# A change to a kernel

A Trainium2 kernel in raw Bass. Each change is traced through the code before it is run; then its result is given, and at the end why.

## The inputs

From the reference program:

~~~python
kernel_name = 'mk_early_fusion_d1_tok_img1024_r4_3e199c'
~~~

The reference program's inputs, by name, type and shape:

~~~text
x: float32 [32, 3, 96, 96]
txt: float32 [32, 128, 256]
L0_tok_W_lin: float32 [256, 768]
L0_tok_b_lin: float32 [256]
L0_tok_class_token: float32 [1, 1, 256]
L0_tok_position_embeddings: float32 [1, 37, 256]
L0_attn_Wq: float32 [256, 256]
L0_attn_bq: float32 [256]
L0_attn_Wk: float32 [256, 256]
L0_attn_bk: float32 [256]
L0_attn_Wv: float32 [256, 256]
L0_attn_bv: float32 [256]
L0_attn_Wp: float32 [256, 256]
L0_attn_bp: float32 [256]
L0_ffn_norm_weight: float32 [256]
L0_ffn_router_w: float32 [8, 256]
L0_ffn_router_b: float32 [8]
L0_ffn_fc1_w: float32 [8, 1024, 256]
L0_ffn_fc1_b: float32 [8, 1024]
L0_ffn_fc2_w: float32 [8, 256, 1024]
L0_ffn_fc2_b: float32 [8, 256]
~~~

## The kernel

This version passes the check below. Parts that the changes do not touch are left out, as marked.

~~~python
from contextlib import ExitStack
import numpy as np
import concourse.bass as bass
from concourse import mybir
F32 = mybir.dt.float32
F32R = mybir.dt.float32r
BF16 = mybir.dt.bfloat16
U32 = mybir.dt.uint32
I32 = mybir.dt.int32
ALU = mybir.AluOpType
ACT = mybir.ActivationFunctionType
AX = mybir.AxisListType
B, CH, IMG, PATCH = 32, 3, 96, 16
# ... lines 14 to 17 left out
T = 1 + NP + NTXT
NH, HD = 16, 16
HC = 128 // HD
STEP = 4
TPAD = 168
S = TPAD // STEP * (STEP - 1)
TE = T + 1
NE, FF = 8, 1024
NTOK = B * T
CAP = NTOK // NE
EPS = 1e-5
NEG = -1e30
MROW = 96
KF = F // 128
KD = D // 128
KFF = FF // 128
GB = 3
NG = -(-B // GB)
SEG = 128 // NE
SEGT = NTOK // SEG
A = 110
NA = CAP // A
NK = SEGT // A
NCOL = NK * NE * SEG
# ... lines 42 to 48 stand in the diff
NT = NPAIR * RT
HROWS = 112
PAIR = 2 * T
PADC = PAIR + 4
BIG0 = T - 128
SMALL = 65
SK = 28
XP = ((0, 1), (1, 4), (4, NG))
HP = ((0, 1), (1, 3), (3, 6), (6, NPAIR))
CF = {}
CB = {}
def _columns():
    f32, bf = {}, {}
    f32["ident"] = np.eye(128)
    ones = np.zeros((128, 2, 32))
    ones[:, 0, :HD] = 1.0
    ones[:, 1, HD:] = 1.0
    f32["ones_eo"] = ones.reshape(128, 64)
    p = np.arange(128)
    f32["same_expert"] = (p[:, None] // SEG == p[None, :] // SEG) * 1.0
    f32["earlier_seg"] = ((p[:, None] // SEG == p[None, :] // SEG) & (p[:, None] < p[None, :])) * 1.0
    f32["row"] = p[:, None] * 1.0
# ... lines 71 to 76 stand in the diff
    bf["ident_b"] = np.eye(128)
    bf["mask_big"] = np.tile(m[BIG0:, SK:], (1, 4))
    ms = np.zeros((128, NH * SK))
    ms[:BIG0] = np.tile(m[:BIG0, :SK], (1, NH))
    bf["mask_small"] = ms
    mt = np.zeros((128, 2, TE))
    mt[:S, :, :T] = m.T[:, None, :]
    mt = mt.reshape(128, 2 * TE)
    bf["mask_keys"] = mt
    bf["iota"] = np.broadcast_to(np.arange(A), (128, A))
    k, _, s = np.meshgrid(np.arange(NK), np.arange(NE), np.arange(SEG), indexing="ij")
    bf["tile_no"] = np.broadcast_to((s * NK + k).reshape(1, NCOL), (128, NCOL))
    return f32, bf
def constants():
    out = []
    for cols, table, dt in zip(_columns(), (CF, CB), (np.dtype("float32"), np.dtype("bfloat16"))):
        at = 0
        for name, a in cols.items():
            table[name] = (at, at + a.shape[1])
            at += a.shape[1]
        out.append(np.concatenate([np.asarray(a, np.float32) for a in cols.values()], axis=1).astype(dt))
    return out
def build(nc, xT, wl, h0, addrows, clsrows, minus, watt, vecs, rowv, w1, w2, b2, const_f, const_b, out):
    ctx = ExitStack()
    with ctx:
        def sb(name, shape, dt=F32):
            return ctx.enter_context(nc.sbuf_tensor(name, shape, dt))
        def sem(name):
            return ctx.enter_context(nc.semaphore(name))
        xn_rows = nc.dram_tensor("xn_rows", (NTOK, D), F32, kind="Internal").ap()
        cf = sb("cf", [128, const_f.shape[1]])
        cb = sb("cb", [128, const_b.shape[1]], BF16)
        def kf(name):
            return cf[:, CF[name][0]:CF[name][1]]
        def kb(name):
            return cb[:, CB[name][0]:CB[name][1]]
        ident, ident_b = kf("ident"), kb("ident_b")
        ones_eo = kf("ones_eo").rearrange("p (w n) -> p w n", w=2)
        vec_s = sb("vec_s", [128, 3 * KD + NE * KFF + KD * NE])
        bq_s, bk_s, bvT = [vec_s[:, i * KD:(i + 1) * KD] for i in range(3)]
        b1_s = vec_s[:, 3 * KD:3 * KD + NE * KFF].rearrange("p (e f) -> p e f", e=NE)
        rw_s = vec_s[:, 3 * KD + NE * KFF:].rearrange("p (k n) -> p k n", k=KD)
        row_s = sb("row_s", [128, 2 * D + NE])
        bp_s, nw_s, rb_s = row_s[:, 0:D], row_s[:, D:2 * D], row_s[:, 2 * D:]
        st, st2 = sb("st", [128, RT, 6]), sb("st2", [128, RT, 6])
        mv, mv2 = sb("mv", [128, RT, 2]), sb("mv2", [128, RT, 2])
        vv, vv2 = sb("vv", [128, RT]), sb("vv2", [128, RT])
# ... lines 124 to 130 stand in the diff
        def cut(arena, *shape, dt=F32):
            n = int(np.prod(shape))
            words = n if dt == F32 else n // 2
            v = arena[:, at[0]:at[0] + words]
            at[0] += words
            assert at[0] <= arena.shape[1], at[0]
            if dt != F32:
                v = v.bitcast(dt)
            if len(shape) > 1:
                names = "abcde"[:len(shape)]
                v = v.rearrange(f"p ({' '.join(names)}) -> p {' '.join(names)}", **dict(zip(names, shape)))
            return v
        ONEB = cut(H, TPE, A, dt=BF16)
        W1 = cut(H, 2, KD, FF)
        W2 = cut(H, 2, KFF, D)
        R_ARENA = sb("r_arena", [128, 8520])
        at[0] = 0
        xT_s = cut(R_ARENA, KF, B * NP)
        wl_s = cut(R_ARENA, KF, D)
        at[0] = 0
        PT = cut(R_ARENA, 4, 4, T)
        yT = cut(R_ARENA, 2, KD, PAIR)
        rS = cut(R_ARENA, KD, T)
        xc = cut(R_ARENA, RT, D)
        xn2 = cut(R_ARENA, 2, RT, D)
        xn2T = cut(R_ARENA, KD, PAIR)
        at[0] = 0
        yw = cut(R_ARENA, NA, D)
        h_raw = cut(R_ARENA, 4, HALF)
        at[0] = 0
        R = cut(R_ARENA, SEGT)
        GT, EQ, CUM, SEL, POS = [cut(R_ARENA, SEGT) for _ in range(5)]
        pr_t = cut(R_ARENA, NCOL)
        gate = cut(R_ARENA, NCOL)
        at[0] = NA * D + 4 * HALF
        pos_t = cut(R_ARENA, NCOL)
        wgt = cut(R_ARENA, NCOL)
        gsum = cut(R_ARENA, TPE)
        GE = cut(R_ARENA, TPE, NA + 1, dt=BF16)
# ... lines 170 to 175 stand in the diff
        tokf = cut(R_ARENA, 2, NA)
        tok_w = cut(R_ARENA, 2, NA)
        tok = tok_w.bitcast(I32)
        wslot = cut(R_ARENA, 2, NA)
        with ExitStack() as early:
            def sb1(name, shape, dt=F32):
                return early.enter_context(nc.sbuf_tensor(name, shape, dt))
            W_s = sb1("W_s", [128, 4, KD, D])
            W_q, W_k, W_v, W_p = [W_s[:, i] for i in range(4)]
            bpe = sb1("bpe", [128, D])
            bvB = sb1("bvB", [128, KD, A])
            emb = sb1("emb", [128, NG, D])
            add_s = sb1("add_s", [128, 2, D])
            cls_s = sb1("cls_s", [NPAIR, 2, D])
            Qp, Kp = sb1("Qp", [128, 3, HC, TE], F32R), sb1("Kp", [128, 3, HC, 2, S], F32R)
            q_hi, q_lo = sb1("q_hi", [128, 2, KD, TE], F32R), sb1("q_lo", [128, 2, KD, TE], F32R)
            k_hi, k_lo = sb1("k_hi", [128, 2, KD, S], F32R), sb1("k_lo", [128, 2, KD, S], F32R)
            minus_s = sb1("minus_s", [2, HC, 2, S])
            mT = sb1("mT", [128, 2, TE], F32R)
            mx = sb1("mx", [128, 2, NH])
            xn1 = sb1("xn1", [128, RT, D])
# ... lines 197 to 199 left out
        xe, b2_s = sb("xe", [128, NA, D]), sb("b2_s", [128, NE, D])
        RHW, warm = sb("RHW", [128, TPE, NV - 2, NA], BF16), sb("warm", [128, 1])
        yt, RHS = sb("yt", [128, 2, D]), sb("RHS", [128, TPE, NV, NA], BF16)
        xeT_hi, xeT_lo = sb("xeT_hi", [128, KD, CAP], F32R), sb("xeT_lo", [128, KD, CAP], F32R)
        W1_hi, W1_lo = sb("W1_hi", [128, KD, FF], F32R), sb("W1_lo", [128, KD, FF], F32R)
        W2_hi, W2_lo = sb("W2_hi", [128, KFF, D], F32R), sb("W2_lo", [128, KFF, D], F32R)
        hT_hi, hT_lo = sb("hT_hi", [128, KFF, CAP], F32R), sb("hT_lo", [128, KFF, CAP], F32R)
        ps_all = ctx.enter_context(nc.psum_tensor("ps_all", [128, 8, 512], F32))
        def bank(i):
            return ps_all[:, i, :]
        def v_rows(i, w, j):
            return V[:, i].rearrange("p w x -> p (w x)")[:, w * 272 - 16 * w + j * 32:w * 272 - 16 * w + j * 32 + 32]
        x_in = [sem(f"x_in{i}") for i in range(3)]
        h_in = [sem(f"h_in{i}") for i in range(4)]
        wl_in, add_in, cf_in, cb_in, w_in, vec_in, row_in = [sem(n) for n in (
            "wl_in", "add_in", "cf_in", "cb_in", "w_in", "vec_in", "row_in")]
        addend_ready = sem("addend_ready")
        cls_moved = [sem(f"cls_moved{i}") for i in range(3)]
        moved = [sem(f"moved{i}") for i in range(NPAIR)]
        emb_mm, emb_ready = sem("emb_mm"), sem("emb_ready")
        bvB_ready, bpe_done, bpe_ready = sem("bvB_ready"), sem("bpe_done"), sem("bpe_ready")
        pinit_done, minus_in, minus_set = sem("pinit_done"), sem("minus_in"), sem("minus_set")
        ln1_chain, ln1_stats, rs1_chain, rs1_ready, xn1_ready = [sem(n) for n in (
            "ln1_chain", "ln1_stats", "rs1_chain", "rs1_ready", "xn1_ready")]
        ln2_chain, ln2_stats, rs2_chain, rs2_ready, xc_ready, xn2_ready = [sem(n) for n in (
            "ln2_chain", "ln2_stats", "rs2_chain", "rs2_ready", "xc_ready", "xn2_ready")]
        bp_added, t1_done, xnT_ready, q_done, q_ready, k_done, k_ready, v_done, v_ready = [sem(n) for n in (
            "bp_added", "t1_done", "xnT_ready", "q_done", "q_ready", "k_done", "k_ready", "v_done", "v_ready")]
        q_hi_ready, k_hi_ready, rows_done, max_ready, mt_done, mT_ready = [sem(n) for n in (
            "q_hi_ready", "k_hi_ready", "rows_done", "max_ready", "mt_done", "mT_ready")]
        st_done, exp_done, pv_done, rs_sum, yT_ready, proj_done, resid_ready = [sem(n) for n in (
            "st_done", "exp_done", "pv_done", "rs_sum", "yT_ready", "proj_done", "resid_ready")]
        t2_done, xn2T_ready, logit_done, logit_ready = [sem(n) for n in (
            "t2_done", "xn2T_ready", "logit_done", "logit_ready")]
        h_stored = sem("h_stored")
        qk_packed = [sem(f"qk_packed{i}") for i in range(3)]
        m_packed = [sem(f"m_packed{i}") for i in range(3)]
        passed = {eng: sem(f"passed_{n}") for n, eng in (("pool", nc.gpsimd), ("act", nc.scalar), ("dve", nc.vector),
                                                       ("pe", nc.tensor), ("sp", nc.sync))}
        xnK_ready = sem("xnK_ready")
# ... lines 240 to 246 stand in the diff
        gathered = sem("gathered")
        xet_done, xeT_ready, fc1_done, h_ready, fc2_done, y_chain, y_ready = [sem(n) for n in (
            "xet_done", "xeT_ready", "fc1_done", "h_ready", "fc2_done", "y_chain", "y_ready")]
        scattered = sem("scattered")
        vals_ready, warm_set, warm_in, slot_chain, ohw_ready, idxw_done, wslot0_ready = [sem(n) for n in (
            "vals_ready", "warm_set", "warm_in", "slot_chain", "ohw_ready", "idxw_done", "wslot0_ready")]
        w1_in, w2_in = [sem("w1_in0"), sem("w1_in1")], [sem("w2_in0"), sem("w2_in1")]
        b2_in = sem("b2_in")
        w1_hi_ready, w1_split, w2_hi_ready, w2_split = [sem(n) for n in (
            "w1_hi_ready", "w1_split", "w2_hi_ready", "w2_split")]
        xe_hi_ready, gelu_done = sem("xe_hi_ready"), sem("gelu_done")
        def apart(eng):
            eng.sem_inc(passed[eng], 1)
        block = ctx.enter_context(nc.Block())
        ROUNDS = range(-4, B + 2)
        @block.sync
        def _(sp):
            cols = [slice(a * GB * NP, min(B, z * GB) * NP) for a, z in XP]
            def load_x(i):
                sp.dma_start(xT_s[:, :, cols[i]], xT[:, :, cols[i]]).then_inc(x_in[i], 16)
            def load_h(i):
# ... lines 268 to 279 left out
            def pack(n):
# ... lines 281 to 286 left out
                for row, src in enumerate((q_hi, q_hi, q_lo)):
                    sp.dma_start(Qp[32 * row:32 * row + 32, i, :, :].bitcast(F32), src[:, h, :, :].bitcast(F32)).then_inc(qk_packed[i], 16)
                sp.wait_ge(k_ready, n + 1)
                for row, src in enumerate((k_hi, k_lo, k_hi)):
                    for w in range(2):
                        sp.dma_start(Kp[32 * row + HD * w:32 * row + HD * w + HD, i, :, w, :].bitcast(F32),
# ... lines 293 to 345 left out
            for e in range(NE):
                sp.dma_start(b2_s[0:A, e, :], b2[e:e + 1, :].to_broadcast([A, D])).then_inc(b2_in, 16)
            def weights(e, u):
                sp.wait_ge(w1_split, KD * e - KD)
                apart(sp)
                sp.dma_start(W1[:, u, :, :], w1[e].rearrange("(k p) f -> p k f", p=128)).then_inc(w1_in[u], 16)
                sp.wait_ge(w2_split, KFF * e - KFF)
                apart(sp)
                sp.dma_start(W2[:, u, :, :], w2[e].rearrange("(k p) d -> p k d", p=128)).then_inc(w2_in[u], 16)
            with sp.Fori(1, NE // 2) as it:
                for u in range(2):
                    weights(2 * it + u, u)
            sp.wait_ge(scattered, 16 * NA * NE)
        @block.gpsimd
        def _(pool):
# ... lines 361 to 368 left out
            def rstd1(n):
                pool.wait_ge(ln1_stats, RT * n + RT)
                apart(pool)
                pool.tensor_scalar(vv[0:A, :], mv[0:A, :, 1], EPS, 1.0, ALU.add, ALU.mult).then_inc(rs1_chain, 1)
                pool.wait_ge(rs1_chain, n + 1)
                apart(pool)
                pool.tensor_tensor(rs[0:A, :], vv[0:A, :], kf("minus_half")[0:A], ALU.pow).then_inc(rs1_ready, 1)
            def add_bp(n):
                pool.wait_ge(xn1_ready, RT * n + RT)
                apart(pool)
                if n == 0:
                    pool.wait_ge(bpe_ready, 1)
                    apart(pool)
                for r in range(RT):
                    pool.tensor_tensor(H4[0:A, n, r, :], H4[0:A, n, r, :], bpe[0:A, :], ALU.add).then_inc(bp_added, 1)
            def scale2(p):
                pool.wait_ge(ln2_stats, RT * p + RT)
                apart(pool)
                pool.tensor_scalar(vv2[0:A, :], mv2[0:A, :, 1], 1.0 + EPS, EPS * EPS, ALU.mult, ALU.add)\
                    .then_inc(rs2_chain, 1)
                pool.wait_ge(rs2_chain, p + 1)
                apart(pool)
                pool.tensor_tensor(rs2[0:A, :], vv2[0:A, :], kf("minus_half")[0:A], ALU.pow).then_inc(rs2_ready, 1)
            def norm_weight(p):
                if p >= 2:
                    pool.wait_ge(xn_stored[p % 2], 16 * (p // 2))
                    apart(pool)
                    pool.wait_ge(t2_done, 2 * p - 2)
                    apart(pool)
                if p == 0:
                    pool.wait_ge(row_in, 16)
                    apart(pool)
                for r in range(RT):
                    pool.wait_ge(xc_ready, RT * p + r + 1)
                    apart(pool)
                    pool.tensor_tensor(xn2[0:A, p % 2, r, :], xc[0:A, r, :], nw_s[0:A, :], ALU.mult)\
                        .then_inc(xn2_ready, 1)
            def keep_keys(n, u):
                if u == 0:
                    pool.wait_ge(xnT_ready, 2 * n + 2)
                    apart(pool)
                if n >= 2:
                    pool.wait_ge(v_done, 2 * n + u - 3)
                    apart(pool)
# ... lines 413 to 416 left out
            apart(pool)
# ... lines 418 to 434 left out
            apart(pool)
            pool.memset(tok_w[0:A, 1, 0:1], 0.0).then_inc(warm_set, 1)
            vals = VAL[0:A, :, :].rearrange("p c v -> p v c")
            pool.tensor_copy(vals[:, 0], kf("row")[0:A, 0:1].to_broadcast([A, NCOL])).then_inc(vals_ready, 1)
            pool.tensor_copy(vals[:, 1], kb("tile_no")[0:A, :]).then_inc(vals_ready, 1)
            pool.wait_ge(warm_set, 1)
            apart(pool)
            pool.indirect_dma_start(xe[0:A, 0, :], None, xn_rows, bass.IndirectOffsetOnAxis(tok[0:A, 1, 0:1], 0),
                                    bounds_check=NTOK - 1).then_inc(warm_in, 16)
            for k in range(KD):
                pool.wait_ge(w1_hi_ready, k + 1)
                apart(pool)
                pool.tensor_tensor(W1_lo[:, k, :], W1[:, 0, k, :], W1_hi[:, k, :].bitcast(F32), ALU.subtract)\
                    .then_inc(w1_split, 1)
            for f in range(KFF):
                pool.wait_ge(w2_hi_ready, f + 1)
                apart(pool)
                pool.tensor_tensor(W2_lo[:, f, :], W2[:, 0, f, :], W2_hi[:, f, :].bitcast(F32), ALU.subtract)\
                    .then_inc(w2_split, 1)
            pool.wait_ge(warm_in, 16)
            def gather(e, u):
                pool.wait_ge(tok_ready, e + 1)
                apart(pool)
                for a in range(NA):
                    pool.indirect_dma_start(xe[0:A, a, :], None, xn_rows,
                                            bass.IndirectOffsetOnAxis(tok[0:A, u, a:a + 1], 0),
                                            bounds_check=NTOK - 1).then_inc(gathered, 16)
            rows_out = out.rearrange("b t d -> (b t) d")
            def scatter(e, u, again):
                for a in range(NA):
                    pool.wait_ge(y_ready, NA * e + a + 1)
                    apart(pool)
                    if again and a == 0:
                        pool.wait_ge(scattered, 16 * NA * e)
                        apart(pool)
                    pool.indirect_dma_start(rows_out, bass.IndirectOffsetOnAxis(tok[0:A, u, a:a + 1], 0),
                                            yw[0:A, a, :], None, bounds_check=NTOK - 1,
                                            compute_op=ALU.add).then_inc(scattered, 16)
            def regather(e, u):
                pool.wait_ge(xet_done, 4 * e)
                apart(pool)
# ... lines 476 to 479 left out
            with pool.Fori(0, NE // 2 - 1) as it:
                regather(2 * it + 2, 0)
                scatter(2 * it + 1, 1, True)
                regather(2 * it + 3, 1)
                scatter(2 * it + 2, 0, True)
            scatter(NE - 1, 1, True)
        @block.scalar
        def _(act):
# ... lines 488 to 494 left out
            act.dma_start(row_s[:, :], rowv.rearrange("(o n) -> o n", o=1).to_broadcast([128, 2 * D + NE]))\
# ... lines 496 to 504 left out
            def copy_q(n):
# ... lines 506 to 508 left out
                for c in range(KD):
                    act.activation(q_hi[:, n % 2, c, :], bank(6)[:, c * TE:(c + 1) * TE], ACT.Identity,
                                   bias=bq_s[:, c:c + 1]).then_inc(q_hi_ready, 1)
            def copy_k(n):
                act.wait_ge(k_done, n + 1)
                for c in range(KD):
                    act.activation(k_hi[:, n % 2, c, :], bank(7)[:, c * S:(c + 1) * S], ACT.Identity,
                                   bias=bk_s[:, c:c + 1]).then_inc(k_hi_ready, 1)
# ... lines 517 to 523 left out
            def exps(b, g):
# ... lines 525 to 528 left out
                act.activation(PT[0:S, g, :, :].rearrange("p (k h) t -> p k h t", k=2),
                               pair[:, :, :, 0:T], ACT.Exp,
                               scale=float(HD) ** -0.5).then_inc(exp_done, 1)
# ... lines 532 to 539 left out
                act.dma_start(Kp[MROW:MROW + 2, i].bitcast(F32), minus_s[:, :, :, :]).then_inc(minus_set, 16)
            act.wait_ge(vec_in, 16)
            act.wait_ge(pinit_done, 4)
            for b in ROUNDS:
                n, u = divmod(b, 2)
                if 0 <= b + 2 < B:
                    copy_q(b + 2)
                if 0 <= b < B:
                    exps(b, 0)
                if 0 <= b + 2 < B:
                    copy_k(b + 2)
                if 0 <= b < B:
                    exps(b, 1)
                if 0 <= b + 2 < B:
                    copy_v(b + 2)
                if 0 <= b < B:
                    exps(b, 2)
                if u == 1 and n + 2 < NPAIR:
                    copy_xnT(n + 2)
                if 0 <= b < B:
                    exps(b, 3)
                if u == 1 and 0 <= n - 1 < NPAIR:
# ... lines 562 to 567 stand in the diff
                    act.activation(xeT_hi[:, i // 2, (i % 2) * HALF:(i % 2 + 1) * HALF], bank(7 - i % 2)[:, 0:HALF],
                                   ACT.Copy).then_inc(xe_hi_ready, 1)
            def high_W1(e, u, seen):
                act.wait_ge(w1_in[u], seen)
                for k in range(KD):
                    act.activation(W1_hi[:, k, :], W1[:, u, k, :], ACT.Copy).then_inc(w1_hi_ready, 1)
            def gelus(e):
                for f in range(KFF):
                    for j in range(2):
                        n = 2 * f + j
                        act.wait_ge(fc1_done, 16 * e + n + 1)
                        apart(act)
                        if n >= 4 or not isinstance(e, int):
                            act.wait_ge(h_ready, 16 * e + n - 3)
                            apart(act)
                        act.activation(hT_hi[:, f, j * HALF:(j + 1) * HALF], bank(n % 4)[:, 0:HALF], ACT.Gelu,
                                       bias=b1_s[:, e, f:f + 1]).then_inc(gelu_done, 1)
                        act.activation(h_raw[:, n % 4, :], bank(n % 4)[:, 0:HALF], ACT.Gelu,
                                       bias=b1_s[:, e, f:f + 1]).then_inc(gelu_done, 1)
            high_W1(0, 0, 16)
            act.wait_ge(w2_in[0], 16)
            for f in range(KFF):
                act.activation(W2_hi[:, f, :], W2[:, 0, f, :], ACT.Copy).then_inc(w2_hi_ready, 1)
            act.activation(warm[:, :], kf("row"), ACT.Gelu)
# ... lines 592 to 595 left out
            with act.Fori(0, NE // 2 - 1) as it:
                gelus(2 * it + 1)
                high_W1(2 * it + 2, 0, 16 * it + 32)
                high_xeT(2 * it + 2)
                gelus(2 * it + 2)
                high_W1(2 * it + 3, 1, 16 * it + 32)
                high_xeT(2 * it + 3)
# ... lines 603 to 605 left out
        def _(pe):
            def embed(g):
                n = min(GB, B - g * GB) * NP
                for i, (a, z) in enumerate(XP):
# ... lines 610 to 635 left out
            def keys(n, free):
# ... lines 637 to 652 left out
            def row_scores(n, i, free):
# ... lines 654 to 667 left out
                for j, h in enumerate(pairs):
# ... lines 669 to 749 left out
            def early_rounds():
# ... lines 751 to 759 left out
                keys(0, key_bank(-2))
                values(0)
                queries(1, query_bank(-1))
                keys(1, key_bank(-1))
# ... lines 764 to 780 left out
            def round_of(b):
# ... lines 782 to 790 left out
                if has_q:
                    keys(b + 2, key_bank(b))
# ... lines 793 to 813 left out
                    project(n - 1, 1, (v_ready, b + 3) if has_q else (xn2T_ready, 2 * (n - 2) + 2))
                if u == 1 and has_t1:
                    transposes1(n + 2, 1, (v_ready, b + 3))
                if has_s:
                    key_scores(b, 3)
                if u == 0 and has_p:
                    project(n - 1, 2, (resid_ready, RT * (n - 1) + 1))
                if u == 1 and has_p:
                    for c in range(KD):
                        transposes2(n - 1, c, (xnT_ready, 2 * (n + 2) + c + 1) if has_t1 else
                                    ((k_ready, v_ready)[c], b + 3) if has_q else (resid_ready, RT * (n - 1) + 3 - c))
                if has_s:
                    mix_values(b, 0)
                    mix_values(b, 1)
                if u == 1 and has_p:
                    route(n - 1)
            pe.wait_ge(wl_in, 16)
            early_rounds()
            for b in range(0, B + 2):
                round_of(b)
            pe.wait_ge(probs_ready, 1)
# ... lines 835 to 843 stand in the diff
            pe.wait_ge(cnt2_ready, 3)
            pe.matmul(bank(2)[:, 0:1], kf("earlier_seg"), tk[:, 5:6], start=True, stop=True).then_inc(off_done, 1)
            pe.wait_ge(slots_ready, 1)
            for k in range(NK):
                mm = pe.transpose(bank(5)[0:A, k * 128:(k + 1) * 128], POS[:, k * A:(k + 1) * A], ident)
            mm.then_inc(st_t_done, 1)
            def first_tokens():
                pe.wait_ge(oh_ready, NK + 1)
                for i in range(TPE):
                    mm = pe.matmul(bank(6)[0:A, 0:2 * NA], ONEB[0:A, i, :],
                                   RHS[0:A, i, 0:2, :].rearrange("p v a -> p (v a)"),
                                   start=(i == 0), stop=(i == TPE - 1))
                mm.then_inc(idx_done, 1)
            def first_weights():
                pe.wait_ge(ohw_ready, 1)
                for i in range(TPE):
                    mm = pe.matmul(bank(4)[0:A, 0:(NV - 2) * NA], ONEB[0:A, i, :],
                                   RHW[0:A, i, :, :].rearrange("p v a -> p (v a)"),
                                   start=(i == 0), stop=(i == TPE - 1))
                mm.then_inc(idxw_done, 1)
            def slot_values(e, again):
# ... lines 865 to 885 left out
            def fc1(e, parts):
# ... lines 887 to 889 left out
                for f in parts:
                    for j in range(2):
# ... lines 892 to 897 left out
                        for i, (w, x, k) in enumerate(terms):
# ... lines 899 to 901 left out
            def fc2(e, tiles):
                for a in tiles:
# ... lines 904 to 908 left out
                    for i, (h, w, f) in enumerate(terms):
# ... lines 910 to 929 left out
            with pe.Fori(0, NE // 2 - 1) as it:
                expert(2 * it + 1)
                expert(2 * it + 2)
# ... lines 933 to 936 left out
        def _(dve):
            dve.wait_ge(add_in, 32)
            dve.tensor_tensor(add_s[0:GB * NP, 0, :], add_s[0:GB * NP, 0, :], add_s[0:GB * NP, 1, :], ALU.add)\
               .then_inc(addend_ready, 1)
            dve.tensor_tensor(cls_s[:, 0, :], cls_s[:, 0, :], cls_s[:, 1, :], ALU.add).then_inc(addend_ready, 1)
            dve.wait_ge(addend_ready, 2)
            def embedded(g):
                n = min(GB, B - g * GB) * NP
                dve.wait_ge(emb_mm, g + 1)
                dve.tensor_tensor(emb[0:n, g, :], bank(g % 4)[0:n, 0:D], add_s[0:n, 0, :], ALU.add)\
                   .then_inc(emb_ready, 1)
            def stats(n, s, m, chain, ready):
                for r in range(RT):
                    dve.bn_stats(s[0:A, r, :], H4[0:A, n, r, :]).then_inc(chain, 1)
                for r in range(RT):
                    dve.wait_ge(chain, RT * n + r + 1)
                    apart(dve)
                    dve.bn_aggr(m[0:A, r, :], s[0:A, r, :]).then_inc(ready, 1)
            def normalise(n, dst, m, r, ready):
                for t in range(RT):
                    dve.tensor_scalar(dst[0:A, t, :], H4[0:A, n, t, :], m[0:A, t, 0:1], r[0:A, t:t + 1],
                                      ALU.subtract, ALU.mult).then_inc(ready, 1)
# ... lines 959 to 968 left out
            def ln2_stats_of(p):
                dve.wait_ge(resid_ready, RT * p + RT)
                apart(dve)
# ... lines 972 to 977 left out
            def residual(p, r):
                dve.wait_ge(proj_done, RT * p + r + 1)
                dve.wait_ge(bp_added, RT * p + r + 1)
                dve.tensor_tensor(H4[0:A, p, r, :], H4[0:A, p, r, :], bank(7 - r % 2)[0:A, 0:D], ALU.add)\
                   .then_inc(resid_ready, 1)
            def low_parts(n, src, bias, hi, lo, width, hi_ready, ready):
                dve.wait_ge(hi_ready, 2 * n + 2)
                for c in range(KD):
                    ins = dve.scalar_tensor_tensor(lo[:, n % 2, c, :], src[:, c * width:(c + 1) * width],
                                                   bias[:, c:c + 1], hi[:, n % 2, c, :].bitcast(F32),
                                                   ALU.add, ALU.subtract)
# ... lines 989 to 1009 left out
            def heads_out(b, c):
# ... lines 1011 to 1016 left out
                dve.tensor_tensor(yT[:, n % 2, c, u * T:(u + 1) * T], bank(2 + c)[:, 0:T], rS[:, c, :], ALU.mult)\
                   .then_inc(yT_ready, 1)
            def copy_logits(p):
                dve.wait_ge(logit_done, p + 1)
                bias = rb_s[0:A, :].rearrange("p (o e) -> p o e", o=1).to_broadcast([A, RT, NE])
                dve.tensor_tensor(L[0:A, RT * p:RT * p + RT, :],
                                  bank(7)[0:A, 0:RT * NE].rearrange("p (r e) -> p r e", r=RT), bias, ALU.add)\
                   .then_inc(logit_ready, 1)
            def round_of(b):
# ... lines 1026 to 1036 left out
                if b == -3:
                    dve.wait_ge(vec_in, 16)
                    for k in range(KD):
                        ins = dve.tensor_copy(bvB[:, k, :], bvT[:, k:k + 1].to_broadcast([128, A]))
                    ins.then_inc(bvB_ready, 1)
                if b == -1:
# ... lines 1043 to 1047 left out
                    dve.tensor_tensor(bpe[0:A, :], bank(5)[0:A, 0:D], bp_s[0:A, :], ALU.add).then_inc(bpe_ready, 1)
# ... lines 1049 to 1073 left out
                    for r in range(RT):
                        residual(n - 1, r)
                if has_s:
                    heads_out(b, 0)
                    heads_out(b, 1)
                if u == 1 and has_p:
                    copy_logits(n - 1)
            embedded(0)
            for b in ROUNDS:
                round_of(b)
            dve.wait_ge(logit_ready, NPAIR)
            dve.tensor_reduce(SEL[0:A, 0:NT], L[0:A], AX.X, ALU.max).then_inc(sm_chain, 1)
            dve.wait_ge(sm_chain, 1)
            top = SEL[0:A, 0:NT].rearrange("p (b o) -> p b o", o=1).to_broadcast([A, NT, NE])
            dve.tensor_tensor(L[0:A], L[0:A], top, ALU.subtract).then_inc(sm_shift, 1)
            dve.wait_ge(sm_exp, 1)
            dve.tensor_reduce(SEL[0:A, NT:2 * NT], L[0:A], AX.X, ALU.add).then_inc(sm_chain, 1)
            dve.wait_ge(sm_chain, 2)
            dve.reciprocal(SEL[0:A, 2 * NT:3 * NT], SEL[0:A, NT:2 * NT]).then_inc(sm_chain, 1)
            dve.wait_ge(sm_chain, 3)
            inv = SEL[0:A, 2 * NT:3 * NT].rearrange("p (s k o) -> p s k o", k=NK, o=1).to_broadcast([A, SEG, NK, NE])
# ... lines 1095 to 1133 stand in the diff
            dve.wait_ge(cnt2_ready, 2)
            link(dve.tensor_tensor_scan(CUM[:, :], kf("ones"), EQ[:, :], 0.0, ALU.mult, ALU.add))
            dve.wait_ge(off_done, 1)
            link(dve.tensor_copy(tk[:, 6:8], bank(1)[:, 0:2]))
            link(dve.tensor_scalar(tk[:, 8:9], tk[:, 6:7], -1.0, float(CAP), ALU.mult, ALU.add))
            link(dve.tensor_tensor(tk[:, 4:5], tk[:, 8:9], tk[:, 7:8], ALU.subtract))
            link(dve.scalar_tensor_tensor(EQ[:, :], CUM[:, :], tk[:, 4:5], EQ[:, :], ALU.is_le, ALU.mult))
            dve.scalar_tensor_tensor(SEL[:, :], EQ[:, :], 1.0, GT[:, :], ALU.mult, ALU.add, accum_out=tk[:, 5:6])\
               .then_inc(cnt2_ready, 1)
            dve.wait_ge(off_done, 2)
            link(dve.tensor_copy(tk[:, 9:10], bank(2)[:, 0:1]))
            link(dve.tensor_tensor_scan(CUM[:, :], kf("ones"), SEL[:, :], tk[:, 9:10], ALU.mult, ALU.add))
            link(dve.tensor_tensor(POS[:, :], CUM[:, :], SEL[:, :], ALU.mult))
            dve.tensor_scalar(POS[:, :], POS[:, :], -1.0, None, ALU.add).then_inc(slots_ready, 1)
            dve.wait_ge(st_t_done, 1)
            link(dve.tensor_copy(pos_t[0:A, :], bank(5)[0:A, 0:NCOL]))
            by_col = lambda ap: ap[0:A, :].rearrange("p (k e s) -> p k e s", k=NK, e=NE)
            vals = VAL[0:A, :, :].rearrange("p (k e s) v -> p v k e s", k=NK, e=NE)
            def slots(e):
                edges = kf("slot_edges")[0:A, :].rearrange("p (o i a) -> p o i a", o=1, i=1)\
                    .to_broadcast([A, NK, SEG, NA + 1])
                slot = by_col(pos_t)[:, :, e, :].rearrange("p k (s o) -> p k s o", o=1)\
                    .to_broadcast([A, NK, SEG, NA + 1])
                place = lambda ap: ap[0:A, :].rearrange("p (k s) -> p k s", k=NK)
                dve.tensor_tensor(GE[0:A].rearrange("p (k s) a -> p k s a", k=NK), slot, edges, ALU.is_ge)\
                   .then_inc(slot_chain, 1)
                dve.wait_ge(slot_chain, 4 * e + 1)
                dve.tensor_reduce(a_t[0:A, :], GE[0:A, :, 1:NA], AX.X, ALU.add).then_inc(slot_chain, 1)
                dve.tensor_tensor(INA[0:A], GE[0:A, :, 0:NA], GE[0:A, :, 1:NA + 1], ALU.subtract)\
                   .then_inc(slot_chain, 1)
                dve.wait_ge(slot_chain, 4 * e + 2)
                dve.scalar_tensor_tensor(place(b_t), place(a_t), -float(A), by_col(pos_t)[:, :, e, :],
                                         ALU.mult, ALU.add).then_inc(slot_chain, 1)
                dve.wait_ge(slot_chain, 4 * e + 4)
            def value_columns(e, dst, first, count, ready):
                inside = INA[0:A].rearrange("p (k s) a -> p k s a", k=NK)
                for v in range(count):
                    val = vals[:, first + v, :, e, :].rearrange("p k (s o) -> p k s o", o=1)\
                        .to_broadcast([A, NK, SEG, NA])
                    ins = dve.tensor_tensor(dst[0:A, :, v, :].rearrange("p (k s) a -> p k s a", k=NK), inside, val,
                                            ALU.mult)
# ... lines 1175 to 1180 left out
            def one_hot_places(e, parts=range(NK)):
                iota = kb("iota")[0:A, :].rearrange("p (o a) -> p o a", o=1).to_broadcast([A, SEG, A])
                if e == 1:
                    dve.wait_ge(idxw_done, 1)
                for k in parts:
                    place = b_t[0:A, k * SEG:(k + 1) * SEG].rearrange("p (s o) -> p s o", o=1)\
                        .to_broadcast([A, SEG, A])
                    dve.tensor_tensor(ONEB[0:A, k * SEG:(k + 1) * SEG, :], place, iota, ALU.is_equal)\
                       .then_inc(oh_ready, 1)
            def gate_weights():
                link(dve.scalar_tensor_tensor(gate[0:A, :], pos_t[0:A, :], 0.0, pr_t[0:A, :], ALU.is_ge, ALU.mult))
                by_e = gate[0:A, :].rearrange("p (k e s) -> p k s e", k=NK, e=NE)
                link(dve.tensor_reduce(gsum[0:A, :].rearrange("p (k s) -> p k s", k=NK), by_e, AX.X, ALU.add))
                link(dve.tensor_scalar(gsum[0:A, :], gsum[0:A, :], 1e-9, None, ALU.max))
                link(dve.reciprocal(gsum[0:A, :], gsum[0:A, :]))
                inv = gsum[0:A, :].rearrange("p (k o s) -> p k o s", k=NK, o=1).to_broadcast([A, NK, NE, SEG])
                link(dve.tensor_tensor(by_col(wgt), by_col(gate), inv, ALU.mult))
                parts = VAL[0:A, :, :].rearrange("p c v -> p v c")
                for i in range(3):
                    link(dve.tensor_copy(parts[:, 2 + i], wgt[0:A, :]))
                    if i < 2:
                        link(dve.tensor_tensor(wgt[0:A, :], wgt[0:A, :], parts[:, 2 + i], ALU.subtract))
            def first_token_ids():
# ... lines 1204 to 1207 left out
                dve.scalar_tensor_tensor(tokf[0:A, 0, :], slotv[0:A, 0, 1, :], float(A), slotv[0:A, 0, 0, :],
                                         ALU.mult, ALU.add).then_inc(tok_chain, 1)
                dve.wait_ge(tok_chain, 2)
                dve.tensor_copy(tok[0:A, 0, :], tokf[0:A, 0, :]).then_inc(tok_ready, 1)
            def first_slot_weights():
# ... lines 1213 to 1216 left out
                dve.tensor_tensor(wslot[0:A, 0, :], slotv[0:A, 0, 2, :], slotv[0:A, 0, 3, :], ALU.add)\
                   .then_inc(tok_chain, 1)
                dve.wait_ge(tok_chain, 4)
                dve.tensor_tensor(wslot[0:A, 0, :], wslot[0:A, 0, :], slotv[0:A, 0, 4, :], ALU.add)\
                   .then_inc(wslot0_ready, 1)
                dve.wait_ge(wslot0_ready, 1)
            def tokens(e, u, again):
# ... lines 1224 to 1229 left out
                dve.scalar_tensor_tensor(tokf[0:A, u, :], slotv[0:A, u, 1, :], float(A), slotv[0:A, u, 0, :],
                                         ALU.mult, ALU.add).then_inc(tok_chain, 1)
                dve.tensor_tensor(wslot[0:A, u, :], slotv[0:A, u, 2, :], slotv[0:A, u, 3, :], ALU.add)\
                   .then_inc(tok_chain, 1)
                dve.wait_ge(tok_chain, 4 * e + 3)
                dve.tensor_tensor(wslot[0:A, u, :], wslot[0:A, u, :], slotv[0:A, u, 4, :], ALU.add)\
                   .then_inc(tok_chain, 1)
                dve.tensor_copy(tok[0:A, u, :], tokf[0:A, u, :]).then_inc(tok_ready, 1)
            def weigh(e, u, tiles, again):
                for a in tiles:
# ... lines 1240 to 1242 left out
                    dve.tensor_tensor(yt[0:A, a % 2, :], bank(4 + a % 2)[0:A, 0:D], b2_s[0:A, e, :], ALU.add)\
                       .then_inc(y_chain, 1)
                    dve.wait_ge(y_chain, NA * e + a + 1)
                    dve.tensor_scalar(yw[0:A, a, :], yt[0:A, a % 2, :], wslot[0:A, u, a:a + 1], None, ALU.mult)\
                       .then_inc(y_ready, 1)
            def low_W1(e, u, parts=range(KD)):
                for k in parts:
                    dve.wait_ge(w1_hi_ready, KD * e + k + 1)
                    dve.tensor_tensor(W1_lo[:, k, :], W1[:, u, k, :], W1_hi[:, k, :].bitcast(F32), ALU.subtract)\
                       .then_inc(w1_split, 1)
            def low_xeT(e, parts=range(4)):
                for i in parts:
                    at_i = (slice(None), i // 2, slice((i % 2) * HALF, (i % 2 + 1) * HALF))
                    dve.wait_ge(xe_hi_ready, 4 * e + i + 1)
                    dve.tensor_tensor(xeT_lo[at_i], bank(7 - i % 2)[:, 0:HALF], xeT_hi[at_i].bitcast(F32),
                                      ALU.subtract).then_inc(xeT_ready, 1)
            def hidden(e, u, seen, parts):
                if 0 in parts:
                    dve.wait_ge(w2_in[u], seen)
                for f in parts:
                    if e > 0:
                        dve.tensor_copy(W2_hi[:, f, :], W2[:, u, f, :]).then_inc(w2_hi_ready, 1)
                    for j in range(2):
# ... lines 1266 to 1268 left out
                        dve.tensor_tensor(hT_lo[:, f, cols], h_raw[:, n % 4, :], hT_hi[:, f, cols].bitcast(F32),
                                          ALU.subtract).then_inc(h_ready, 1)
# ... lines 1271 to 1273 left out
                    dve.tensor_tensor(W2_lo[:, f, :], W2[:, u, f, :], W2_hi[:, f, :].bitcast(F32), ALU.subtract)\
# ... lines 1275 to 1322 left out
def kernel(**inputs):
    import concourse.bacc as _bacc
    from concourse.bass_utils import run_bass_kernel_spmd as _run
    a = {k: np.asarray(v) for k, v in inputs.items()}
    f4 = np.float32
    const_f, const_b = constants()
    perm = np.arange(D).reshape(HC // 2, KD, 2, HD).transpose(1, 2, 3, 0).reshape(D)
    minus = np.zeros((2, HC, 2, S), f4)
# ... lines 1331 to 1337 left out
    h0 = np.zeros((B, T, D), f4)
    h0[:, 1 + NP:] = a["txt"]
    tiles = np.zeros((HROWS, NT, D), f4)
    tiles[:A] = h0.reshape(NT, A, D).transpose(1, 0, 2)
    patch_pos, b_lin = np.tile(pos[1:1 + NP], (GB, 1)), np.broadcast_to(a["L0_tok_b_lin"], (GB * NP, D))
    cls, pos0 = np.broadcast_to(a["L0_tok_class_token"][0, 0], (NPAIR, D)), np.broadcast_to(pos[0], (NPAIR, D))
    attn = lambda n: a["L0_attn_" + n]
    arrays = {
# ... lines 1346 to 1348 left out
        "addrows": np.stack([patch_pos, b_lin], axis=1),
        "clsrows": np.stack([cls, pos0], axis=1),
        "minus": minus,
        "watt": np.stack([rows(attn("Wq")[:, perm]), rows(attn("Wk")[:, perm]), rows(attn("Wv")), rows(attn("Wp"))],
                         axis=1),
        "vecs": np.concatenate([cols(attn("bq")[perm]), cols(attn("bk")[perm]), cols(attn("bv")),
                                cols(a["L0_ffn_fc1_b"].reshape(-1)),
                                rows(a["L0_ffn_router_w"].T).reshape(128, -1)], axis=1),
        "rowv": np.concatenate([attn("bp"), a["L0_ffn_norm_weight"], a["L0_ffn_router_b"]]),
# ... lines 1358 to 1361 left out
    arrays = {k: np.ascontiguousarray(v) for k, v in arrays.items()}
# ... lines 1363 to 1368 left out
~~~

## The check

Each version is built for the chip and then run in the instruction-level simulator with its race detector on. The run must end, and the outputs must be finite and agree with the reference within bounds. A version can fail by a data race, a semaphore race, a deadlock, NaN or inf, wrong values, a read of memory that it has not written, or a refusal by the build. The simulator fills memory that was never written with NaN and refuses most reads of bytes that still belong to an earlier tile.

## Change 1, to the kernel above

~~~diff
--- before.py
+++ after.py
@@ -42,7 +42,9 @@
 TPE = NK * SEG
 NV = 5
 HALF = CAP // 2
-STEPS, UNROLL = 15, 3
+STEPS, DIGIT, NCAND, ONACT = 10, 8, 7, 3
+HALF_STEPS = STEPS // 2
+UNIT = 2.0 ** -16
 SV_AT, TOK_AT = 4, 6
 NPAIR = B // 2
 RT = 3
@@ -71,6 +73,11 @@
     f32["slot_edges"] = np.broadcast_to(np.arange(NA + 1) * float(A), (128, NA + 1))
     f32["minus_half"] = np.full((128, RT), -0.5)
     f32["ones"] = np.ones((128, SEGT))
+    i = np.arange(NCAND + 1)
+    on_act = (i > NCAND - ONACT) * 0.5
+    digits = [float(DIGIT ** (HALF_STEPS - 1 - t)) * -i + on_act for t in range(HALF_STEPS)]
+    f32["cand_steps"] = np.broadcast_to(np.concatenate(digits + [d * UNIT for d in digits]), (128, STEPS * (NCAND + 1)))
+    f32["cand_least"] = np.broadcast_to(np.where(i[1:] > NCAND - ONACT, 2.0 * CAP - NTOK, CAP), (128, NCAND))
     keys = np.array([s // (STEP - 1) * STEP + s % (STEP - 1) for s in range(S)])
     t = np.arange(T)
     m = np.where(keys[None, :] > t[:, None], NEG, 0.0)
@@ -124,7 +131,9 @@
         rs, rs2 = sb("rs", [128, RT]), sb("rs2", [128, RT])
         L = sb("L", [128, NT, NE])
         tk = sb("tk", [128, 16])
-        tku = sb("tku", [128, 10], U32)
+        cand, cand_base = sb("cand", [128, 2, NCAND + 1]), sb("cand_base", [128, 2, NCAND + 1])
+        cnt, met = sb("cnt", [128, NCAND]), sb("met", [128, NCAND])
+        digit, thr_s = sb("digit", [128, 1]), sb("thr_s", [128, 2])
         H = sb("H", [128, NT * D])
         H4 = H[:, :].rearrange("p (n r d) -> p n r d", n=NPAIR, r=RT)
         at = [0]
@@ -170,6 +179,8 @@
         INA = cut(R_ARENA, TPE, NA, dt=BF16)
         a_t = cut(R_ARENA, TPE)
         b_t = cut(R_ARENA, TPE, dt=BF16)
+        SGN = cut(R_ARENA, ONACT, SEGT)
+        top_half, low_half = cut(R_ARENA, SEGT), cut(R_ARENA, SEGT)
         at[0] = 4 * 4 * T + 2 * KD * PAIR + KD * T + 3 * RT * D + KD * PAIR
         VAL = cut(R_ARENA, NCOL, NV + 1, dt=BF16)
         slotv = cut(R_ARENA, 2, NV, NA)
@@ -240,7 +251,9 @@
         xn_stored = [sem("xn_stored0"), sem("xn_stored1")]
         sm_chain, sm_shift, sm_exp, probs_ready, pt_done, R_ready = [sem(n) for n in (
             "sm_chain", "sm_shift", "sm_exp", "probs_ready", "pt_done", "R_ready")]
-        tk_chain, cnt_ready, tot_done = sem("tk_chain"), sem("cnt_ready"), sem("tot_done")
+        bits_split, cand_ready, cand_chain, digit_ready = [sem(n) for n in (
+            "bits_split", "cand_ready", "cand_chain", "digit_ready")]
+        cnt_ready, cnt_act, tot_done, thr_ready = [sem(n) for n in ("cnt_ready", "cnt_act", "tot_done", "thr_ready")]
         sl_chain, cnt2_ready, off_done, slots_ready, st_t_done = [sem(n) for n in (
             "sl_chain", "cnt2_ready", "off_done", "slots_ready", "st_t_done")]
         oh_ready, idx_done, tok_chain, tok_ready = [sem(n) for n in ("oh_ready", "idx_done", "tok_chain", "tok_ready")]
@@ -562,6 +575,18 @@
                     copy_xn2T(n - 1)
             act.wait_ge(sm_shift, 1)
             act.activation(L[0:A, :, :], L[0:A, :, :], ACT.Exp).then_inc(sm_exp, 1)
+            act.activation(warm[:, :], kf("row"), ACT.Sign)
+            steps_of = kf("cand_steps").rearrange("p (t c) -> p t c", c=NCAND + 1)
+            for step in range(STEPS):
+                if step % HALF_STEPS == 0:
+                    act.wait_ge(R_ready, step // HALF_STEPS + 1)
+                    here = steps_of[:, step]
+                else:
+                    act.wait_ge(cand_ready, step)
+                    here = cand[:, step % 2]
+                for c in range(ONACT):
+                    act.activation(SGN[:, c, :], R[:, :], ACT.Sign, bias=here[:, NCAND - ONACT + 1 + c:NCAND - ONACT + 2 + c],
+                                   scale=-1.0, accum_out=cnt[:, NCAND - ONACT + c:NCAND - ONACT + c + 1]).then_inc(cnt_act, 1)
             def high_xeT(e):
                 for i in range(4):
                     act.wait_ge(xet_done, 4 * e + i + 1)
@@ -835,9 +860,10 @@
             for r in range(RT):
                 mm = pe.transpose(bank(0)[:, r * A:(r + 1) * A], pr_t[0:A, r * 128:(r + 1) * 128], ident[0:A, 0:A])
             mm.then_inc(pt_done, 1)
-            with pe.Fori(0, STEPS) as it:
-                pe.wait_ge(cnt_ready, 3 * it + 3)
-                pe.matmul(bank(0)[:, 0:3], kf("same_expert"), tk[:, 1:4], start=True, stop=True).then_inc(tot_done, 1)
+            for step in range(STEPS):
+                pe.wait_ge(cnt_act, ONACT * (step + 1))
+                pe.wait_ge(cnt_ready, (NCAND - ONACT) * (step + 1))
+                pe.matmul(bank(3)[:, 0:NCAND], kf("same_expert"), cnt[:, :], start=True, stop=True).then_inc(tot_done, 1)
             pe.wait_ge(cnt2_ready, 2)
             pe.matmul(bank(1)[:, 0:1], kf("same_expert"), tk[:, 2:3], start=True, stop=True)
             pe.matmul(bank(1)[:, 1:2], kf("earlier_seg"), tk[:, 3:4], start=True, stop=True).then_inc(off_done, 1)
@@ -1095,39 +1121,65 @@
             dve.tensor_tensor(pr_t[0:A, :].rearrange("p (k e s) -> p s k e", k=NK, e=NE),
                               L[0:A].rearrange("p (s k) e -> p s k e", k=NK), inv, ALU.mult).then_inc(probs_ready, 1)
             dve.wait_ge(pt_done, 1)
-            dve.tensor_copy(R[:, :], bank(0)[:, 0:SEGT]).then_inc(R_ready, 1)
-            for c, bits in enumerate((1, 2, 3)):
-                dve.memset(tku[:, 1 + c:2 + c], bits << 28).then_inc(tk_chain, 1)
-            dve.memset(tku[:, 0:1], 0).then_inc(tk_chain, 1)
+            bits = bank(0)[:, 0:SEGT].bitcast(U32)
+            dve.tensor_scalar(top_half.bitcast(U32), bits, 15, None, ALU.logical_shift_right).then_inc(bits_split, 1)
+            dve.tensor_scalar(low_half.bitcast(U32), bits, 0x7fff, None, ALU.bitwise_and).then_inc(bits_split, 1)
+            dve.wait_ge(bits_split, 1)
+            dve.tensor_scalar(R[:, :], top_half.bitcast(U32), -1.0, None, ALU.mult).then_inc(R_ready, 1)
             dve.wait_ge(R_ready, 1)
-            dve.wait_ge(tk_chain, 4)
-            with dve.Fori(0, STEPS // UNROLL) as it:
-                for i in range(UNROLL):
-                    step = UNROLL * it + i
-                    dve.tensor_tensor(tku[:, 4:7], tku[:, 0:1].to_broadcast([128, 3]), tku[:, 1:4], ALU.bitwise_or)\
-                       .then_inc(tk_chain, 1)
-                    dve.wait_ge(tk_chain, 6 * step + 5)
-                    for c, scratch in enumerate((GT, EQ, CUM)):
-                        dve.tensor_scalar(scratch[:, :], R[:, :], tku[:, 4 + c:5 + c].bitcast(F32), None, ALU.is_ge,
-                                          ALU.add, accum_out=tk[:, 1 + c:2 + c]).then_inc(cnt_ready, 1)
-                    dve.tensor_scalar(tku[:, 1:4], tku[:, 1:4], 2, None, ALU.logical_shift_right)\
-                       .then_inc(tk_chain, 1)
-                    dve.wait_ge(tot_done, step + 1)
-                    dve.tensor_scalar(tku[:, 7:10], bank(0)[:, 0:3], float(CAP), None, ALU.is_ge)\
-                       .then_inc(tk_chain, 1)
-                    for c in range(3):
-                        dve.wait_ge(tk_chain, 6 * step + 7 + c)
-                        apart(dve)
-                        dve.copy_predicated(tku[:, 0:1], tku[:, 7 + c:8 + c], tku[:, 4 + c:5 + c])\
-                           .then_inc(tk_chain, 1)
-                    dve.wait_ge(tk_chain, 6 * step + 10)
+            steps_of = kf("cand_steps").rearrange("p (t c) -> p t c", c=NCAND + 1)
+            def weight(step):
+                return -float(DIGIT ** (HALF_STEPS - 1 - step % HALF_STEPS)) * (UNIT if step >= HALF_STEPS else 1.0)
+            def search_step(step, keys):
+                t = step % HALF_STEPS
+                here = steps_of[:, step] if t == 0 else cand[:, step % 2]
+                if step == HALF_STEPS:
+                    dve.sem_inc(cand_ready, 1)
+                for c, scratch in enumerate((GT, EQ, CUM, SEL)):
+                    dve.tensor_scalar(scratch[:, :], keys[:, :], here[:, 1 + c:2 + c], None, ALU.is_le,
+                                      ALU.add, accum_out=cnt[:, c:c + 1]).then_inc(cnt_ready, 1)
+                if step == 0:
+                    dve.wait_ge(bits_split, 2)
+                    dve.tensor_scalar(low_half[:, :], low_half.bitcast(U32), -UNIT, None, ALU.mult)\
+                       .then_inc(bits_split, 1)
+                if t == HALF_STEPS - 1:
+                    base = here
+                elif t == 0:
+                    base = steps_of[:, step + 1]
+                else:
+                    dve.tensor_scalar(cand_base[:, step % 2], steps_of[:, step + 1], here[:, 0:1], None, ALU.add)\
+                       .then_inc(cand_chain, 1)
+                    base = cand_base[:, step % 2]
+                dve.wait_ge(tot_done, step + 1)
+                dve.scalar_tensor_tensor(met[:, :], bank(3)[:, 0:NCAND], 1.0, kf("cand_least"), ALU.mult, ALU.is_ge,
+                                         accum_out=digit[:, :]).then_inc(digit_ready, 1)
+                dve.wait_ge(digit_ready, step + 1)
+                if t == HALF_STEPS - 1:
+                    i = step // HALF_STEPS
+                    dve.scalar_tensor_tensor(thr_s[:, i:i + 1], digit[:, :], weight(step), base[:, 0:1],
+                                             ALU.mult, ALU.add).then_inc(thr_ready, 1)
+                    dve.wait_ge(thr_ready, i + 1)
+                else:
+                    if t > 0:
+                        dve.wait_ge(cand_chain, (step - 1) // HALF_STEPS * (HALF_STEPS - 2) + t)
+                    dve.scalar_tensor_tensor(cand[:, (step + 1) % 2], digit[:, :].to_broadcast([128, NCAND + 1]),
+                                             weight(step), base, ALU.mult, ALU.add).then_inc(cand_ready, 1)
+                    dve.wait_ge(cand_ready, step + 1 + step // HALF_STEPS)
+            for step in range(HALF_STEPS):
+                search_step(step, R)
+            dve.wait_ge(bits_split, 3)
+            dve.scalar_tensor_tensor(R[:, :], R[:, :], thr_s[:, 0:1], low_half[:, :], ALU.subtract, ALU.add)\
+               .then_inc(R_ready, 1)
+            dve.wait_ge(R_ready, 2)
+            for step in range(HALF_STEPS, STEPS):
+                search_step(step, R)
             chain = [0]
             def link(ins):
                 chain[0] += 1
                 ins.then_inc(sl_chain, 1)
                 dve.wait_ge(sl_chain, chain[0])
-            thr = tku[:, 0:1].bitcast(F32)
-            dve.tensor_scalar(GT[:, :], R[:, :], thr, None, ALU.is_gt, ALU.add, accum_out=tk[:, 2:3])\
+            thr = thr_s[:, 1:2]
+            dve.tensor_scalar(GT[:, :], R[:, :], thr, None, ALU.is_lt, ALU.add, accum_out=tk[:, 2:3])\
                .then_inc(cnt2_ready, 1)
             dve.tensor_scalar(EQ[:, :], R[:, :], thr, None, ALU.is_equal, ALU.add, accum_out=tk[:, 3:4])\
                .then_inc(cnt2_ready, 1)
~~~

### Trace

1. Hunks in order.
 - Constants: STEPS 15 to 10; DIGIT=8, NCAND=7, ONACT=3, HALF_STEPS=5, UNIT=2^-16; UNROLL goes.
 - Table: `cand_steps` (10*8=80 columns) and `cand_least` (7).
 - SBUF: `tku` goes; `cand`, `cand_base`, `cnt`, `met`, `digit`, `thr_s` come.
 - R_ARENA: `SGN` (3*330 words), `top_half`, `low_half` (330 each).
 - Semaphores: `tk_chain` goes; `bits_split`, `cand_ready`, `cand_chain`, `digit_ready`, `cnt_act`, `thr_ready` come.
 - ScalarE: ten steps of three Sign passes into `SGN`, accumulating in `cnt[:, 4:7]`.
 - TensorE: ten unrolled matmuls into bank 3, 7 columns.
 - VectorE: bit split of bank 0, ten `search_step` calls, `R` rewritten between halves, threshold in `thr_s[:, 1:2]`, `is_gt` becomes `is_lt`.

2. Sizes. SEG=16 and A=110; RT*A=330=PAIR gives T=165, NTOK=5280, CAP=660, NA=6, SEGT=330, NCOL=384, TPE=48. With D=KD*128=256, the arena cursor starts at 1536+1320=2856. `pos_t` and `wgt` bring it to 3624, `gsum` 3672, `GE` 3840, `INA` 3984, `a_t` 4032, `b_t` 4056, `SGN` 5046, `top_half` 5376, `low_half` 5706. `VAL` starts at 2640+1320+330+2304+660=7254, so they do not meet and the 8520 assert holds. Outside the arena growth is about half a KiB per partition.

3. Who used words 4056 to 5706 before? `rS` 3960..4290, `xc` 4290..5058, `xn2` 5058..6594. Readers of `xc` are the Pool multiplies, ordered through `xn2_ready`, the TensorE transposes and `logit_done`. `xn2` slot 0 is also the source of pair 14's store, which raises `xn_stored[0]`; Pool waits printed in `norm_weight` reach only pair 12 for that slot. Whether a left-out wait orders that store before the VectorE write of `top_half` is not printed. This stays open, not established.

4. Values of the first half. `bits >> 15` of a probability up to 0x3f800000 is at most 32512, below 8^5=32768. `R` is minus that. VectorE tests `R <= -k` for candidates 1..4. ScalarE takes Sign(-R - k + 0.5), never zero, giving 2*count-330 per partition. Over 16 partitions that is 2*count-5280, compared with 2*660-5280=-3960 in `cand_least`. The columns match: ScalarE reads `here[:, 5+c]` and writes `cnt[:, 4+c]`; VectorE reads `here[:, 1+c]` and writes `cnt[:, c]`.

5. Values of the second half. `R` becomes -(top-thr) - low*2^-16. For equal top halves this is exact and lies above -0.5; other rows differ by at least one integer and stay on the right side. The sense `is_lt` fits the negated keys. The met count depends on `accum_out` summing after `is_ge`; the printed older use has `ALU.add` as the second operation, so that point is not proved by the code.

6. Operands. The split reads PSUM on VectorE as a 4-byte dtype and writes SBUF. ScalarE reads SBUF only. `met` has one tensor input in PSUM and one in SBUF, within the one-PSUM-input rule in the Trainium skill's "PSUM — Partial Sum Buffer". The bits of `low_half` are written before `bits_split` 2, which is waited before the in-place conversion; `bits_split` 3 is waited before `low_half` enters `R`.

7. Count loop. At step 0 TensorE waits `cnt_act` 3 and `cnt_ready` 4; at step 9, 30 and 40. Each step supplies 3 and 4. VectorE waits `tot_done` step+1 before reading bank 3, and waits `digit_ready` before making the next candidates, so the next matmul cannot overwrite bank 3 or catch `cnt` early. `R` is rewritten only after `tot_done` 5, which follows all fifteen ScalarE reads of that half. These close.

8. `cand_chain`: increments occur at t=1,2,3. Waits: step 1 needs 1, step 3 needs 3, step 6 needs (5//5)*3+1=4, step 8 needs 1*3+3=6. All are met exactly.

9. `cand_ready`, first half. `scalar_tensor_tensor(cand[...]).then_inc(cand_ready, 1)` runs for t<4.
 - Step 0: value 1, VectorE waits 0+1+0=1.
 - Step 1: value 2, waits 2. Step 3: value 4, waits 4.
 - Step 4: t equals HALF_STEPS-1, so the `thr_s` branch runs; no increment, no such wait. The value stays 4.
 ScalarE waits 1 to 4 at its steps 1 to 4 and is satisfied.

10. `cand_ready`, second half. At step 5, `if step == HALF_STEPS: dve.sem_inc(cand_ready, 1)` makes it 5. ScalarE at step 5 waits `R_ready` 2, which was raised. TensorE delivers `tot_done` 6. VectorE then writes `cand[:, 0]` and raises `cand_ready` to 6. The next line is `dve.wait_ge(cand_ready, step + 1 + step // HALF_STEPS)`, with 5+1+1=7.

11. Can anything supply the seventh increment? The name is new in this diff, so no unchanged left-out line raises it. Its only increments are the `sem_inc` and the `then_inc` in `search_step`, both on VectorE; the next one would come from step 6, behind the blocked wait. ScalarE's use, `act.wait_ge(cand_ready, step)`, needs 6 at step 6 and only waits. It runs its three Signs and raises `cnt_act` to 21. TensorE at step 6 then waits `cnt_ready` 28, while VectorE stopped at 24. ScalarE step 7 waits `cand_ready` 7. All three are stuck.

12. Could the extra sequencer increment be double counted or race? It comes after `cand_ready` 4 was waited on VectorE, and ScalarE's next wait on it is 6, which needs the engine increment as well. No wait can be met by a different increment there.

13. Weighing. The wait for 7 against a maximum of 6 is certain on every schedule. The `xn2` slot 0 reuse of step 3 would come earlier in time but is only possible, resting on unseen waits, and the accumulate sense of step 5 is never judged because no output is reached. The forecast is a hang in step 5 of the threshold search.

Verdict before the run: it deadlocks (chance of passing: 3 in 100).

### Result

The version failed with a data race.

~~~text
RaceCondition: Single-core race (core 0)
WRITE(r_arena) without proper synchronization with prior op READ(r_arena) that updates xn_stored0 to 128, but this WRITE only waited on xn_stored0 >= 112. The prior op is SDMA packets on HWDGE queue of SP (qSPDynamicHW) engines 0,1,2,3,4,5,6,7,8,9,10 (#394 on engine 0).
Prior Instruction I-641 :  SP DMACopy wait:S[xn2_ready]>=45 out=[dt.float32@xn_rows_set+1182720:[[256, 110], [28160, 3], [1, 256]]] in=[dt.float32@r_arena_set+5058:[[8520, 110], [256, 3], [1, 256]]] queue=qSPDynamicHW mode=Copy oob_is_err=True cce_op=AluOpType.bypass single_packet=False ant_dge_precooked=True  update:S[xn_stored0]+=16
Current Instruction I-10783 : DVE TensorScalarPtr wait:S[pt_done]>=1 out=[dt.uint32@r_arena_set+5046:[[8520, 128], [1, 330]]] in=[dt.uint32@ps_all_set:[[4096, 128], [1, 330]], 15] op0=AluOpType.logical_shift_right reverse0=False op1=AluOpType.bypass reverse1=False apply_transpose=False is_tensor_scalar_addr=False is_scalar_tensor_tensor=False is_tensor_tensor_scan=False negate_second_output=False  update:S[bits_split]++1
~~~

## Trying a fix

Step 3 left this open: pair 14's `xn2` slot 0 store raises `xn_stored0` to 128, while the `top_half` write knows only 112. VectorE must wait 128, which covers `low_half` too. Step 10's wait for 7 also hangs; only 6 increments exist.

~~~diff
--- before.py
+++ after.py
@@ -1122,4 +1122,5 @@
                               L[0:A].rearrange("p (s k) e -> p s k e", k=NK), inv, ALU.mult).then_inc(probs_ready, 1)
             dve.wait_ge(pt_done, 1)
+            dve.wait_ge(xn_stored[0], 16 * (NPAIR // 2))
             bits = bank(0)[:, 0:SEGT].bitcast(U32)
             dve.tensor_scalar(top_half.bitcast(U32), bits, 15, None, ALU.logical_shift_right).then_inc(bits_split, 1)
@@ -1165,5 +1166,5 @@
                     dve.scalar_tensor_tensor(cand[:, (step + 1) % 2], digit[:, :].to_broadcast([128, NCAND + 1]),
                                              weight(step), base, ALU.mult, ALU.add).then_inc(cand_ready, 1)
-                    dve.wait_ge(cand_ready, step + 1 + step // HALF_STEPS)
+                    dve.wait_ge(cand_ready, step + 1)
             for step in range(HALF_STEPS):
                 search_step(step, R)
~~~

Eight even pairs give 128, so both split writes follow the last slot 0 read; slot 1 starts at word 5826, beyond `low_half`'s end at 5706. The extra increment fills step 4's gap, so steps 5 to 8 now reach 6 to 9, as ScalarE expects. No space is added. The remaining risk is an unseen count or the accumulate sense of `is_ge`; a pass is likely. Chance of passing: 83 in 100.

The patched version passed the check.

The run confirms that the two edits together pass; neither was tested alone, and the patched version was not run on a chip. The patch cures both faults. "VectorE must wait 128" is too strong: halves cut clear of `xn2` would need no such wait. "Only 6 increments exist" is false: nine are written, six reachable before that wait.

## Why change 1 failed

An engine may overwrite a DMA's source only when its write is ordered after that DMA's reads, as a wait for that DMA's full completion count shows: by the Trainium skill's page "DMA: Bandwidth & Descriptors", only the full 16 of a DMA means that all its data has landed. In the printed kernel no later buffer is cut over `xn2`, so its last stores needed no wait for reuse. A chip has the same missing order, so rows of `xn_rows` could be corrupted. The second rule: a wait's count must be reachable without increments that stand behind it.

The trace in hindsight. Step 3 reached the place, then left it: "This stays open, not established". Step 13 ranked it below the hang as "only possible". A race detector judges missing order, not luck, and this write comes before any search step. The printed layout already pointed to the answer: nothing printed reuses `xn2` after the last pair before the change, so VectorE had no memory-reuse reason to wait for its last stores, and the diff adds no wait on `xn_stored`. Steps 2 and 3 had the layout right, and the pair that the printed Pool waits reach, but did not turn this into counts.

The hang in steps 10 and 11 recounts correctly. It was not seen in a run, since the race stopped the first one. In the patched version the wait in step 5 asks for 6, which `dve.sem_inc(cand_ready, 1)` and that step's own increment reach.

To carry over. When new scratch is cut over an arena range, compare the last DMA's full completion count for that range with the largest count that the new writer is ordered after, by its own waits or through another engine. Rank a missing order at an earlier instruction above a later certain hang.
